# A change to a kernel

A Trainium2 kernel in raw Bass. Each change is traced through the code before it is run; then its result is given, and at the end why.

## The inputs

From the reference program:

~~~python
kernel_name = 'mk_flamingo_gated_d4_seqx_r8_9f570c'
~~~

The reference program's inputs, by name, type and shape:

~~~text
x: float32 [4, 512, 128]
ctx_1024: float32 [4, 154, 128]
mask_BxS2_bf1: bool [4, 154]
g_xattn: float32 [4]
g_ffn: float32 [4]
L0_xattn_Wq: float32 [128, 128]
L0_xattn_Wk: float32 [128, 128]
L0_xattn_Wv: float32 [128, 128]
L0_xattn_Wo: float32 [128, 128]
L0_xattn_q_norm_w: float32 [8]
L0_xattn_k_norm_w: float32 [8]
L0_ffn_gate_w: float32 [128, 8]
L0_ffn_gate_b: float32 [8]
L0_ffn_w1: float32 [8, 128, 512]
L0_ffn_b1: float32 [8, 512]
L0_ffn_w2: float32 [8, 512, 128]
L0_ffn_b2: float32 [8, 128]
L1_xattn_Wq: float32 [128, 1024]
L1_xattn_bq: float32 [1024]
L1_xattn_Wk: float32 [128, 1024]
L1_xattn_bk: float32 [1024]
L1_xattn_Wv: float32 [128, 1024]
L1_xattn_bv: float32 [1024]
L1_xattn_Wo: float32 [1024, 128]
L1_xattn_bo: float32 [128]
L1_xattn_ln_gamma: float32 [128]
L1_xattn_ln_beta: float32 [128]
L1_ffn_gate_w: float32 [128, 8]
L1_ffn_gate_up_w: float32 [8, 128, 512]
L1_ffn_down_w: float32 [8, 256, 128]
L2_xattn_Wq: float32 [128, 128]
L2_xattn_bq: float32 [128]
L2_xattn_Wk: float32 [128, 128]
L2_xattn_bk: float32 [128]
L2_xattn_Wv: float32 [128, 128]
L2_xattn_bv: float32 [128]
L2_xattn_Wo: float32 [128, 128]
L2_xattn_bo: float32 [128]
L2_ffn_w_ln1: float32 [128]
L2_ffn_Wq: float32 [128, 1024]
L2_ffn_Wkva: float32 [128, 48]
L2_ffn_Wkvb: float32 [16, 512]
L2_ffn_Wo: float32 [1024, 128]
L2_ffn_w_ln2: float32 [128]
L2_ffn_Wgate: float32 [128, 8]
L2_ffn_expert_bias: float32 [8]
L2_ffn_Wg: float32 [8, 128, 64]
L2_ffn_Wu: float32 [8, 128, 64]
L2_ffn_Wd: float32 [8, 64, 128]
L2_ffn_sWg: float32 [1, 128, 64]
L2_ffn_sWu: float32 [1, 128, 64]
L2_ffn_sWd: float32 [1, 64, 128]
L3_xattn_wq: float32 [8, 8]
L3_xattn_bq: float32 [8]
L3_xattn_wk: float32 [8, 8]
L3_xattn_bk: float32 [8]
L3_xattn_wv: float32 [8, 8]
L3_xattn_bv: float32 [8]
L3_xattn_wo: float32 [128, 128]
L3_xattn_bo: float32 [128]
L3_ffn_gate_w: float32 [16, 128]
L3_ffn_w_gate_up: float32 [16, 128, 128]
L3_ffn_w_down: float32 [16, 64, 128]
L3_ffn_shared_w_gate: float32 [352, 128]
L3_ffn_shared_w_up: float32 [352, 128]
L3_ffn_shared_w_down: float32 [128, 352]
L3_ffn_shared_gate_w: float32 [1, 128]
~~~

## The kernel

This version passes the check below. Parts that the changes do not touch are left out, as marked.

~~~python
from contextlib import ExitStack
import concourse.bass as bass
from concourse import mybir
import numpy as np
F32 = mybir.dt.float32
BF16 = mybir.dt.bfloat16
U8 = mybir.dt.uint8
ALU = mybir.AluOpType
ACT = mybir.ActivationFunctionType
X_AXIS = mybir.AxisListType.X
P = 128
D = 128
B = 4
SEQ = 512
QT = SEQ // P
# ... lines 16 to 174 left out
def wide_attention(core, L, w, gate, loaded, n_loads, late_loads, slots_out, slots_gate, grouped):
# ... lines 176 to 186 left out
    back = [nc.alloc_semaphore(f"{L}_back{b}") for b in range(B)]
    with ExitStack() as scope:
# ... lines 189 to 217 left out
        with nc.Block() as block:
            @block.sync
            def _(sp):
                sp.wait_ge(back[1], 16 * 2 * QT)
# ... lines 222 to 224 left out
            def _(pool):
                def fetch(b, k0, k1):
                    for k in range(k0, k1):
                        t, r = k // 2, k % 2
                        n = b * QT + t
                        nc.gpsimd.indirect_dma_start(out=results[b][:, k * D:(k + 1) * D], out_offset=None, in_=slots_out,
                                                     in_offset=bass.IndirectOffsetOnAxis(core.slot_of[:, r, n:n + 1], 0)).then_inc(back[b], 16)
# ... lines 232 to 504 left out
            def _(dve):
                v = Steps(dve, s["vec"], 0, 0)
                def summed(b):
                    dve.wait_ge(back[b], 16 * 2 * QT)
# ... lines 509 to 594 left out
                for n in range(NS + 5):
# ... lines 596 to 625 left out
                    if b == B - 1:
                        if g == 0:
                            grouped.spread(0)
# ... lines 629 to 666 left out
def narrow_attention(core, L, w, gate, kind, loaded, n_loads, late_loads=(), router=None, dispatch=None, pending=None):
# ... lines 668 to 685 left out
    with ExitStack() as scope:
# ... lines 687 to 747 left out
        with nc.Block() as block:
# ... lines 749 to 1219 left out
            def _(dve):
# ... lines 1221 to 1353 left out
                        nc.vector.tensor_tensor(oT[:, cols], ov[:, cols], rsum[:, cols], ALU.mult).then_inc(s["on"], 1)
# ... lines 1355 to 1406 left out
                for b in range(B):
# ... lines 1408 to 1424 left out
                    if dispatch and b >= B - 2:
                        dispatch.spread(b - B + 2)
# ... lines 1427 to 1431 left out
                    if router and b == B - 2:
                        router.spread(dve, v)
# ... lines 1434 to 1446 left out
class Router:
# ... lines 1448 to 1472 left out
    def spread(self, dve, v):
# ... lines 1474 to 1746 left out
class Dispatch:
    GROUPS = ((0, 8), (8, 12), (12, 16))
    HOSTED = 5
    def __init__(self, core, scope, L, w, loaded, n_loads, capacity, slots_in, zeroed):
# ... lines 1751 to 1754 left out
        self.s = {n: core.nc.alloc_semaphore(f"{L}_{n}") for n in (
            "const", "var", "sd", "xn", "xt_ps", "xt", "lg_ps", "lg", "cum", "gap", "rank_ps", "slot", "of", "spread")}
# ... lines 1757 to 1764 left out
        self.before = sb("before", [P, 3, E], BF16)
# ... lines 1766 to 1768 left out
        self.to = sb("to", [P, 2, NT], mybir.dt.uint32)
# ... lines 1770 to 1785 left out
    def spread(self, k):
# ... lines 1787 to 1896 left out
    def scatter(self, pool, k, rows, t0, t1):
# ... lines 1898 to 1901 left out
        for n in range(first + t0, first + t1):
            for r in range(2):
                pool.indirect_dma_start(out=self.slots_in, out_offset=bass.IndirectOffsetOnAxis(self.to[:, r, n:n + 1], 0),
                                        in_=rows[:, n - first, :], in_offset=None).then_inc(self.s["spread"], 16)
# ... lines 1906 to 1918 left out
def sparse_experts(dispatch, L, w, loaded, n_loads, b2, slots_out):
# ... lines 1920 to 1932 left out
    with ExitStack() as scope:
# ... lines 1934 to 1945 left out
        with nc.Block() as block:
            @block.sync
            def _(sp):
                sp.dma_start(b2b[:], b2.partition_broadcast(P)).then_inc(s["b2_in"], 16)
                sp.wait_ge(dispatch.s["spread"], 16 * 2 * NT)
# ... lines 1951 to 2020 left out
            def _(dve):
                v = Steps(dve, s["vec"], 0, 0)
                dispatch.spread(2)
# ... lines 2024 to 2052 left out
class Grouped:
    TILES = 23
    ROOM = 24
    def __init__(self, core, scope, L, w, loaded, n_loads, slots_in, zeroed):
# ... lines 2057 to 2059 left out
        self.s = {n: core.nc.alloc_semaphore(f"{L}_{n}") for n in (
            "const", "var", "sd", "xn", "xt_ps", "xt", "lg_ps", "lg", "cum", "gap", "rank_ps", "rank", "slot", "table", "spread")}
# ... lines 2062 to 2075 left out
        self.to = core.slot_of
# ... lines 2077 to 2096 left out
    def spread(self, k):
# ... lines 2098 to 2136 left out
        revb = self.rev[:].unsqueeze(1).to_broadcast([P, n, E])
        if r == 0:
            dve.wait_ge(s["const"], self.N_CONST)
            dve.wait_ge(s["lg_ps"], k + 1)
            nc.vector.tensor_copy(lg, self.core.psum[:, bank, 0:n * E].rearrange("p (t e) -> p t e", e=E)).then_inc(s["lg"], 1)
            dve.wait_ge(s["lg"], k + 1)
        src = lg2 if r else lg
        v.step(nc.vector.tensor_reduce(self.top[:, r, :], src, X_AXIS, ALU.max))
        v.done()
        v.step(nc.vector.tensor_tensor(eq, src, self.across(self.top[:, r, :]), ALU.is_equal))
        v.done()
        v.step(nc.vector.tensor_tensor(score, eq, revb, ALU.mult))
        v.done()
        v.step(nc.vector.tensor_reduce(self.pick[:], score, X_AXIS, ALU.max))
        v.done()
        v.step(nc.vector.tensor_tensor(self.oh[:, r], revb, self.across(self.pick[:]), ALU.is_equal))
        v.done()
        if r == 0:
            v.step(nc.vector.scalar_tensor_tensor(out=lg2, in0=self.oh[:, 0], scalar=-3e38, in1=lg, op0=ALU.mult, op1=ALU.add))
            v.done()
            return
        v.step(nc.vector.tensor_tensor(self.mask[:], self.oh[:, 0], self.oh[:, 1], ALU.add))
        v.done()
        v.step(nc.vector.tensor_reduce(eq[:, 0, :], self.mask[:].rearrange("p t e -> p e t"), X_AXIS, ALU.add))
        v.done()
        nc.vector.tensor_copy(self.picks[:], eq[:, 0, :]).then_inc(s["cum"], 1)
        nc.vector.tensor_tensor(self.gap[:, n * k:n * (k + 1)], self.top[:, 0, :], self.top[:, 1, :], ALU.subtract).then_inc(s["gap"], 1)
    def ranks(self, pe, k, bank):
        nc, E, n = self.nc, self.E, 2 * QT
        out = self.core.psum[:, bank, :]
        pe.wait_ge(self.s["cum"], k + 1)
        for t in range(n):
            own = out[:, t * E:(t + 1) * E]
            nc.tensor.matmul(own, self.tri[:], self.mask[:, t, :], start=True, stop=(t == 0))
            for j in range(t):
                nc.tensor.matmul(own, self.core.oneb[:], self.mask[:, j, :], start=False, stop=(j == t - 1))
        nc.tensor.matmul(out[:, n * E:(n + 1) * E], self.core.oneb[:], self.picks[:], start=True, stop=True).then_inc(self.s["rank_ps"], 1)
    def place(self, dve, v, k, bank):
        nc, s, E, n = self.nc, self.s, self.E, 2 * QT
        ranks = self.rank[:, 0:n * E].rearrange("p (t e) -> p t e", e=E)
        count = self.rank[:, n * E:(n + 1) * E]
        part = self.work[:, 0:n * E].rearrange("p (a b) -> p a b", b=E)
        chosen = self.work[:, 2 * n * E:4 * n * E].rearrange("p (r t e) -> p r t e", r=2, e=E)
        dve.wait_ge(s["rank_ps"], k + 1)
        dve.wait_ge(s["gap"], k + 1)
        nc.vector.tensor_copy(self.rank[:], self.core.psum[:, bank, 0:(n + 1) * E]).then_inc(s["rank"], 1)
        dve.wait_ge(s["rank"], k + 1)
        square = [P, E, E]
        v.step(nc.vector.tensor_tensor(part, count.unsqueeze(2).to_broadcast(square), self.step[:].unsqueeze(1).to_broadcast(square), ALU.is_gt))
        v.done()
        v.step(nc.vector.tensor_reduce(self.tiles[:], part, X_AXIS, ALU.add))
        v.done()
        v.step(nc.vector.tensor_tensor(part, self.low[:], self.tiles[:].unsqueeze(1).to_broadcast(square), ALU.mult))
        v.done()
        v.step(nc.vector.tensor_reduce(self.start[:], part, X_AXIS, ALU.add))
        v.done()
        v.step(nc.vector.tensor_scalar(self.first[:], self.start[:], float(P), -1.0, ALU.mult, ALU.add))
        v.done()
        v.step(nc.vector.tensor_tensor(ranks, ranks, self.first[:].unsqueeze(1).to_broadcast([P, n, E]), ALU.add))
        v.done()
        v.step(nc.vector.tensor_tensor(chosen, self.oh[:], ranks.unsqueeze(1).to_broadcast([P, 2, n, E]), ALU.mult))
        v.done()
        v.step(nc.vector.tensor_reduce(self.top[:], chosen, X_AXIS, ALU.add))
        v.done()
        nc.vector.tensor_copy(self.to[:, :, n * k:n * (k + 1)], self.top[:]).then_inc(s["slot"], 1)
    def table(self, dve, v, k):
        nc, E, R = self.nc, self.E, self.ROOM
        shape = [1, R, E]
        part = self.work[0:1, 0:R * E].rearrange("p (i e) -> p i e", e=E)
        own = self.rank[0:1, 0:R]
        dve.wait_ge(self.s["slot"], k + 1)
        v.step(nc.vector.tensor_tensor(part, self.order[0:1, :].unsqueeze(2).to_broadcast(shape), self.start[0:1, :].unsqueeze(1).to_broadcast(shape), ALU.is_ge))
        v.done()
        v.step(nc.vector.tensor_reduce(own, part, X_AXIS, ALU.add))
        v.done()
        nc.vector.tensor_scalar(self.of[:, k, :], own, -1.0, None, ALU.add).then_inc(self.s["table"], 1)
    def scatter(self, pool, k, rows, t0, t1):
        pool.wait_ge(self.zeroed, 16 * len(self.slots_in))
        pool.wait_ge(self.s["xn"], 2 * (k + 1))
        pool.wait_ge(self.s["slot"], k + 1)
# ... lines 2217 to 2222 stand in the diff
    pairs = got.rearrange("p (k d) -> p k d", d=D)
    own = core.slot_wt[:, b * QT:(b + 1) * QT, :].rearrange("p t r -> p (t r)")
    v.step(core.nc.vector.tensor_tensor(pairs, pairs, own.unsqueeze(2).to_broadcast([P, 2 * QT, D]), ALU.mult))
    v.done()
class Pending:
    def __init__(self, source, gate):
        self.source, self.gate = source, gate
def grouped_experts(grouped, L, w, gate, loaded, n_loads, slots_out):
    core, nc, slots_in = grouped.core, grouped.core.nc, grouped.slots_in
    psum, g = core.psum, grouped.s
    TILES, F = grouped.TILES, 256
    GROUPS, QUADS = 2, (grouped.TILES + 3) // 4
    STEPS = TILES + 3
    ADD_AT = (11, 12, 13, 19, 20, 21)
    TURN, UP, HT, Y, ROUTE = 0, (1, 2), (3, 4), (5, 6), 7
    s = {n: nc.alloc_semaphore(f"{L}_{n}") for n in (
        "vec", "th", "st_ps", "st", "up", "silu", "hid", "ht_ps", "ht", "down", "y", "summed")}
    rows_in = [nc.alloc_semaphore(f"{L}_rows_in{q}") for q in range(GROUPS * QUADS)]
    stored = [nc.alloc_semaphore(f"{L}_stored{q}") for q in range(GROUPS * QUADS)]
    back = [nc.alloc_semaphore(f"{L}_back{b}") for b in range(2)]
    def in_quad(q):
        return min(4, TILES - 4 * (q % QUADS))
    def quad_of(i):
        return i // TILES * QUADS + i % TILES // 4
    with ExitStack() as scope:
        def sb(name, shape, dt=F32):
            return scope.enter_context(nc.sbuf_tensor(f"{L}_{name}", shape, dt))
        xn = sb("xn", [P, 2, QT, D])
        xT = sb("xT", [P, 2, SEQ])
        xs = sb("xs", [P, GROUPS * QUADS, 4, D])
        xsT = sb("xsT", [P, 2, SEQ])
        sg = sb("sg", [P, 2, F])
        hid = sb("hid", [P, 3, F])
        hidT = sb("hidT", [P, 2, F])
        ys = sb("ys", [P, 3, 4, D])
        got = sb("got", [P, 2, 2 * QT * D])
        new = sb("new", [P, QT, D])
        parts = sb("parts", [P, QT, 6])
        mv = sb("mv", [P, QT, 2])
        wt = core.slot_wt
        with nc.Block() as block:
            @block.sync
            def _(sp):
                def loads(k):
                    sp.wait_ge(g["spread"], 16 * 4 * QT * (k + 1))
                    for q in range(k * QUADS, (k + 1) * QUADS):
                        r0 = (q % QUADS) * SEQ
                        m = in_quad(q)
                        sp.dma_start(xs[:, q, 0:m, :], slots_in[k][r0:r0 + m * P, :].rearrange("(t p) d -> p t d", p=P)).then_inc(rows_in[q], 16)
                def stores(k, q0, q1):
                    for q in range(k * QUADS + q0, k * QUADS + q1):
                        r0 = (q % QUADS) * SEQ
                        m = in_quad(q)
                        sp.wait_ge(s["y"], q + 1)
                        sp.dma_start(slots_out[k][r0:r0 + m * P, :].rearrange("(t p) d -> p t d", p=P), ys[:, q % 3, 0:m, :]).then_inc(stored[q], 16)
                loads(0)
                stores(0, 0, QUADS - 2)
                loads(1)
                stores(0, QUADS - 2, QUADS)
                stores(1, 0, QUADS)
                for q in range(QUADS, 2 * QUADS):
                    sp.wait_ge(stored[q], 16)
            @block.gpsimd
            def _(pool):
                grouped.scatter(nc.gpsimd, 1, xn[:].rearrange("p b t d -> p (b t) d"), 0, 2 * QT)
                for q in range(QUADS):
                    pool.wait_ge(stored[q], 16)
# ... lines 2290 to 2295 stand in the diff
            @block.tensor
            def _(pe):
                expert = {}
                def turn(q):
                    pe.wait_ge(rows_in[q], 16)
                    if q:
                        pe.wait_ge(s["st"], q)
                    for t in range(in_quad(q)):
                        last = nc.tensor.transpose(psum[:, TURN, t * P:(t + 1) * P], xs[:, q, t, :], core.ident[:])
                    last.then_inc(s["st_ps"], 1)
                def experts(k):
                    pe.wait_ge(g["table"], k + 1)
                    for x in range(TILES):
                        expert[k * TILES + x] = pe.value_load(grouped.of[0:1, k, x:x + 1], min_val=0, max_val=grouped.E - 1)
                def up(i):
                    q, t = quad_of(i), i % TILES % 4
                    if t == 0:
                        pe.wait_ge(s["st"], q + 1)
                    if i >= len(UP):
                        pe.wait_ge(s["hid"], i - len(UP) + 1)
                    nc.tensor.matmul(psum[:, UP[i % len(UP)], :], xsT[:, q % 2, t * P:(t + 1) * P],
                                     w["gu"][:, bass.ds(expert[i], 1), :].rearrange("p a f -> p (a f)"), start=True, stop=True).then_inc(s["up"], 1)
                def hiddenT(i):
                    pe.wait_ge(s["hid"], i + 1)
                    if i >= len(HT):
                        pe.wait_ge(s["ht"], i - len(HT) + 1)
                    for c in range(2):
                        last = nc.tensor.transpose(psum[:, HT[i % len(HT)], c * P:(c + 1) * P], hid[:, i % 3, c * P:(c + 1) * P], core.ident[:])
                    last.then_inc(s["ht_ps"], 1)
                def down(i):
                    q, t = quad_of(i), i % TILES % 4
                    pe.wait_ge(s["ht"], i + 1)
                    if t == 0 and q >= len(Y):
                        pe.wait_ge(s["y"], q - len(Y) + 1)
                    for c in range(2):
                        last = nc.tensor.matmul(psum[:, Y[q % len(Y)], t * P:(t + 1) * P], hidT[:, i % 2, c * P:(c + 1) * P],
                                                w["dn"][:, bass.ds(expert[i], 1), c, :].rearrange("p a d -> p (a d)"), start=(c == 0), stop=(c == 1))
                    last.then_inc(s["down"], 1)
                pe.wait_ge(loaded, 16 * n_loads)
                experts(0)
                turn(0)
                grouped.rowsT(pe, 2, xn[:, 0], ROUTE)
                grouped.rowsT(pe, 3, xn[:, 1], Y[1])
                for k in range(GROUPS):
                    if k:
                        experts(k)
                        turn(k * QUADS)
                    for x in range(STEPS):
                        i = k * TILES + x
                        if x < TILES:
                            up(i)
                        if x < TILES and x % 4 == 1 and x // 4 + 1 < QUADS:
                            turn(k * QUADS + x // 4 + 1)
                        if 0 <= x - 2 < TILES:
                            hiddenT(i - 2)
                        if 0 <= x - 3 < TILES:
                            down(i - 3)
                        if k == 0 and x == 1:
                            grouped.logits(pe, 1, [xT[:, 0], xT[:, 1]], ROUTE)
                        if k == 0 and x == 5:
                            pe.wait_ge(g["lg"], 2)
                            grouped.ranks(pe, 1, ROUTE)
            @block.scalar
            def _(act):
                def turned(q):
                    act.wait_ge(s["st_ps"], q + 1)
                    if q >= 2:
                        last = (q - 2) // QUADS * TILES + min((q - 2) % QUADS * 4 + 4, TILES)
                        act.wait_ge(s["up"], last)
                    m = in_quad(q) * P
                    nc.scalar.activation(xsT[:, q % 2, 0:m], psum[:, TURN, 0:m], ACT.Copy).then_inc(s["st"], 1)
                def silu(i):
                    act.wait_ge(s["up"], i + 1)
                    if i >= 2:
                        act.wait_ge(s["hid"], i - 1)
                    nc.scalar.activation(sg[:, i % 2, :], psum[:, UP[i % len(UP)], 0:F], ACT.Silu).then_inc(s["silu"], 1)
                def hidden_out(i):
                    act.wait_ge(s["ht_ps"], i + 1)
                    if i >= 2:
                        act.wait_ge(s["down"], i - 1)
# ... lines 2376 to 2395 left out
            def _(dve):
# ... lines 2397 to 2409 left out
                def added(b, part):
                    rows = new[:].rearrange("p t d -> p (t d)")
                    if part == 0:
                        dve.wait_ge(back[b], 16 * 2 * QT)
# ... lines 2414 to 2421 left out
                grouped.spread(1)
# ... lines 2423 to 2446 left out
def causal_attention(core, L, w, x1, loaded, n_loads, router):
# ... lines 2448 to 2472 left out
    with ExitStack() as scope:
# ... lines 2474 to 2527 left out
        with nc.Block() as block:
# ... lines 2529 to 2800 left out
            def _(dve):
# ... lines 2802 to 2875 left out
                for i in range(N + LAG + 3):
# ... lines 2877 to 2882 left out
                    if i == NEXT:
                        router.spread(dve, v)
# ... lines 2885 to 3146 left out
~~~

## The check

Each version is built for the chip and then run in the instruction-level simulator with its race detector on. The run must end, and the outputs must be finite and agree with the reference within bounds. A version can fail by a data race, a semaphore race, a deadlock, NaN or inf, wrong values, a read of memory that it has not written, or a refusal by the build. The simulator fills memory that was never written with NaN and refuses most reads of bytes that still belong to an earlier tile.

## Change 1, to the kernel above

~~~diff
--- before.py
+++ after.py
@@ -2217,6 +2217,8 @@
         for t in range(t0, t1):
             n = 2 * QT * k + t
             for r in range(2):
+                if k and r == 0:
+                    pool.wait_ge(self.s["spread"], 16 * 2 * n)
                 pool.indirect_dma_start(out=self.slots_in[k], out_offset=bass.IndirectOffsetOnAxis(self.to[:, r, n:n + 1], 0),
                                         in_=rows[:, t, :], in_offset=None).then_inc(self.s["spread"], 16)
 def weighted(core, v, got, b):
@@ -2290,6 +2292,8 @@
                 for b in range(2):
                     for x in range(2 * QT):
                         t, r = x // 2, x % 2
+                        if x and r == 0:
+                            pool.wait_ge(back[b], 16 * x)
                         n = b * QT + t
                         nc.gpsimd.indirect_dma_start(out=got[:, b, x * D:(x + 1) * D], out_offset=None, in_=slots_out[0],
                                                      in_offset=bass.IndirectOffsetOnAxis(grouped.to[:, r, n:n + 1], 0)).then_inc(back[b], 16)
~~~

### Trace

1. Hunk one, `Grouped.scatter`: for k nonzero and r == 0 the Pool queue waits for `self.s["spread"]` to reach `16 * 2 * n` before a tile's two indirect writes from `rows` into `slots_in[k]`. Hunk two, Pool body of `grouped_experts`: for even x above 0 it waits for `back[b]` to reach `16 * x` before gathering from `slots_out[0]` into `got[:, b, ...]`. No shape, buffer, index or increment changes.

2. Run hunk one with QT = 4. The call is `grouped.scatter(nc.gpsimd, 1, ..., 0, 2 * QT)`, so k = 1, t runs 0..7 and n = 8 + t. The new thresholds are 256 at t = 0, 288 at t = 1, 384 at t = 4, and 480 at t = 7.

3. Can `spread` reach 256 at t = 0? The k = 1 call itself has added nothing yet, so all of it must come from k = 0. Eight tiles times two choices times 16 gives 256. The k = 0 calls are in left-out code, but `loads(0)` waits for `16 * 4 * QT` = 256 and `loads(1)` for 512. The k = 1 call adds exactly 8 * 2 * 16 = 256, so the passing code must receive the other 256 from k = 0. `rows_in` for group 0 also depends on those writes.

4. Could those k = 0 writes depend on the k = 1 scatter, making a cycle? `grouped.spread(0)` stands in `wide_attention`, whose block comes ahead of the expert block where `grouped.spread(1)` stands. Here the Pool body begins with the k = 1 scatter and later only gathers, so no k = 0 write sits behind the new wait in the printed body. Closed by that order.

5. Middle trips: at t = 4 the DMAs issued are 16 of k = 0 and 8 of k = 1, 24 * 16 = 384, equal to the threshold. At t = 7, 30 * 16 = 480. Final total 512, the value `loads(1)` needs.

6. Can a wait be met by a mixture of partial increments? The Trainium skill on DMA warns that several transfers in flight on one semaphore can fill a count meant for an earlier one. Each new threshold equals the sum of every increment issued so far; a later DMA is issued only after the wait. No other increment can stand in. As for the SP wait for 256, no k = 1 increment exists before all k = 0 increments have landed. The SP wait for 512 is the final full total.

7. Is the condition missing a case? For r == 1 no wait is added, so two DMAs of one tile share the semaphore in flight; the next even trip waits for both. They read `rows[:, t, :]` and write `slots_in[1]` at slots computed for different choices, and `of`/`to` contents are untouched. Their concurrency existed already in wider form, so this hunk creates no new pair of accesses.

8. Hunk two: x runs 0..7 for each b. Waits come at x = 2, 4, 6 with thresholds 32, 64, 96. Increments before x = 2 are two DMAs, 32; before x = 6 six, 96. `back` is a list of two fresh semaphores, one per b, so b = 1 restarts at 0 and counts its own. After x = 7 each holds 128, which matches `dve.wait_ge(back[b], 16 * 2 * QT)`. Had b shared one semaphore the thresholds would be wrong; the `for b in range(2)` allocation closes that.

9. Can the slower Pool stream deadlock? Pool's new waits depend only on DMAs it has already issued, and those need no engine afterwards. SP in `loads(1)` waits for 512, which Pool reaches without `stored`. Pool then waits for `stored[q]` of quads 0..5; SP issues the last of these after `loads(1)`. The gathers follow. The VectorE consumers of `back` are partly left out, yet the new waits add no edge from them to Pool, so no cycle forms.

10. Operands: `wait_ge` on `pool` is already used in both bodies, for `self.s["xn"]` and `stored[q]`. The names `n`, `r`, `x`, `b` are bound: `n` is assigned ahead of the inner r loop, and `r` ahead of the test in hunk two. No space changes.

11. Weighing: both hunks only add ordering. The riskiest addition is the 256 threshold at k = 1, t = 0, because its producers lie in left-out code; `sp.wait_ge(g["spread"], 16 * 4 * QT * (k + 1))` fixes the totals and closes it. The forecast is that the version passes.

Verdict before the run: it passes the check (chance of passing: 96 in 100).

### Result

The version passed the check. It also gave the right result on a Trainium2 chip.

## Why change 1 passed

A near version failed with a semaphore race:

~~~text
SemaphoreRace: Pool (I-6317) waits for semaphore $139 L1f_spread >= 272, which can be met by Pool (I-6311) (incremented it to 272) and also by Pool (I-6314) (incremented it to 288): on hardware the wait may pass after either.
~~~

From that version to this one:

~~~diff
--- before.py
+++ after.py
@@ -2218,7 +2218,6 @@
             n = 2 * QT * k + t
             for r in range(2):
-                issued = 2 * n + r
-                if k and issued > 4 * QT + 1:
-                    pool.wait_ge(self.s["spread"], 16 * (issued - 1))
+                if k and r == 0:
+                    pool.wait_ge(self.s["spread"], 16 * 2 * n)
                 pool.indirect_dma_start(out=self.slots_in[k], out_offset=bass.IndirectOffsetOnAxis(self.to[:, r, n:n + 1], 0),
                                         in_=rows[:, t, :], in_offset=None).then_inc(self.s["spread"], 16)
@@ -2294,6 +2293,6 @@
                     for x in range(2 * QT):
                         t, r = x // 2, x % 2
-                        if x >= 2:
-                            pool.wait_ge(back[b], 16 * (x - 1))
+                        if x and r == 0:
+                            pool.wait_ge(back[b], 16 * x)
                         n = b * QT + t
                         nc.gpsimd.indirect_dma_start(out=got[:, b, x * D:(x + 1) * D], out_offset=None, in_=slots_out[0],
~~~

The place most likely to break is a wait on a semaphore that several indirect DMAs in flight all raise. The new `pool.wait_ge(self.s["spread"], 16 * 2 * n)` asks for every increment issued before it: 256 at n = 8, 288 at n = 9, 480 at n = 15. In the gathers, `pool.wait_ge(back[b], 16 * x)` asks for 32, 64 and 96, again the full sum for that b. From the first new wait on a semaphore onward, at most the two DMAs of one tile are in flight on that semaphore, and the next wait on it requires both.

The near version waited for `16 * (issued - 1)`, one DMA short. Its first such wait comes at issued = 18, for 272, when 18 DMAs worth 288 have been issued. The message names exactly this: Pool I-6311 or I-6314 can meet `L1f_spread >= 272`. Its gather wait, `16 * (x - 1)`, has the same shape, but no message names it.

The rule behind the message is that an increment which a wait does not count must be ordered after the wait, or after the increments which the wait counts. The Trainium skill on DMA gives the reason: two DMAs in flight that share one semaphore can fill each other's count. The new waits add no cycle, since they depend only on earlier Pool DMAs, which need nothing issued later.

The trace in hindsight. The forecast was right. Step 6 decided it: each threshold equals the sum of all increments issued so far. Step 8 applied the same count to `back[b]`, and steps 3 to 5 recount to 256, 384, 480 and 512. Step 3 inferred the k = 0 calls, which are left out, from the 256 and 512 waits of `loads`, and step 9 touched VectorE code that is partly left out. The pass settles the doubt about reaching 256 and the doubt about a cycle; the separate chip run gave the right result.

To carry over. When a change throttles DMAs that share one semaphore, check that each wait asks for the full sum of the increments issued before it, or that each increment it leaves out is ordered after the ones it counts; without that order, a wait one DMA short can be met by either of two in flight.
